# MoE phase: down projection moved one chunk further behind the up projection, with more hidden and output buffers

A Trainium2 kernel in raw Bass, reviewed for correctness before it was run.

## The reference

~~~python
import numpy as np
import jax
import jax.numpy as jnp
def _softmax(x, axis=-1):
    return jax.nn.softmax(x, axis=axis)
def _gelu(x):
    return jax.nn.gelu(x, approximate=True)
def _silu(x):
    return jax.nn.silu(x)
def _sigmoid(x):
    return jax.nn.sigmoid(x)
def _layernorm(x, axis=-1, eps=1e-05):
    m = jnp.mean(x, axis=axis, keepdims=True)
    v = jnp.var(x, axis=axis, keepdims=True)
    return (x - m) / jnp.sqrt(v + eps)
def _scatter_add(tgt, idx, src, axis=0):
    return tgt.at[idx].add(src)
def _segment_sum(src, seg, n):
    return jax.ops.segment_sum(src, seg, n)
kernel_name = 'mk_metaformer_d2_conv_nhwc256_r4_9fd320'
def setup_inputs(seed: int=0):
    np.random.seed(seed)
    _w = jnp.asarray
    def _rec_inputs():
        import jax
        import jax.numpy as jnp
        _gk = jax.random.key(seed)
        x = -0.000125 + 0.9999 * jax.random.normal(jax.random.fold_in(_gk, 1), (32, 16, 16, 64), jnp.float32)
        return x
    x = _rec_inputs()
    def _L0_conv_setup():
        import jax, jax.numpy as jnp
        import numpy as np
        WS = 8
        HEADS = 8
        HEAD_DIM = 32
        DIM = 64
        DISP = WS // 2
        NEG = float('-inf')
        def _masks():
            n = WS * WS
            m = DISP * WS
            ul = np.zeros((n, n), np.float32)
            ul[-m:, :-m] = NEG
            ul[:-m, -m:] = NEG
            lr = np.zeros((WS, WS, WS, WS), np.float32)
            lr[:, -DISP:, :, :-DISP] = NEG
            lr[:, :-DISP, :, -DISP:] = NEG
            return (jnp.asarray(ul), jnp.asarray(lr.reshape(n, n)))
        def _rel_idx():
            idx = np.array([[x, y] for x in range(WS) for y in range(WS)])
            return idx[None, :, :] - idx[:, None, :] + WS - 1
        key = jax.random.key(seed)
        ks = jax.random.split(key, 5)
        b, H, W = (32, 16, 16)
        inner = HEADS * HEAD_DIM
        return {'x': jax.random.normal(ks[0], (b, H, W, DIM), jnp.float32), 'w_qkv': jax.random.normal(ks[1], (DIM, 3 * inner), jnp.float32) / np.sqrt(DIM).astype(np.float32), 'pos_emb': jax.random.normal(ks[2], (2 * WS - 1, 2 * WS - 1), jnp.float32), 'w_out': jax.random.normal(ks[3], (inner, DIM), jnp.float32) / np.sqrt(inner).astype(np.float32), 'b_out': jax.random.normal(ks[4], (DIM,), jnp.float32)}
    _L0_conv_all = _L0_conv_setup()
    _L0_conv_in = {k: v for k, v in _L0_conv_all.items() if k in ('w_qkv', 'pos_emb', 'w_out', 'b_out')}
    del _L0_conv_all
    def _L0_ffn_setup():
        import jax, jax.numpy as jnp
        import numpy as np
        D_MODEL = 64
        N_EXPERTS = 16
        HIDDEN = 128
        SCALE = 0.02
        key = jax.random.key(seed)
        ks = jax.random.split(key, 5)
        x = jax.random.normal(ks[0], (4, 2048, D_MODEL), dtype=jnp.float32)
        gate_w = jax.random.normal(ks[1], (D_MODEL, N_EXPERTS), dtype=jnp.float32) * SCALE
        gate_b = jnp.zeros((N_EXPERTS,), dtype=jnp.float32)
        w1 = jax.random.normal(ks[2], (N_EXPERTS, D_MODEL, HIDDEN), dtype=jnp.float32) * SCALE
        w2 = jax.random.normal(ks[3], (N_EXPERTS, D_MODEL, HIDDEN), dtype=jnp.float32) * SCALE
        w3 = jax.random.normal(ks[4], (N_EXPERTS, HIDDEN, D_MODEL), dtype=jnp.float32) * SCALE
        return {'x': x, 'gate_w': gate_w, 'gate_b': gate_b, 'w1': w1, 'w2': w2, 'w3': w3}
    _L0_ffn_all = _L0_ffn_setup()
    _L0_ffn_in = {k: v for k, v in _L0_ffn_all.items() if k in ('gate_w', 'gate_b', 'w1', 'w2', 'w3')}
    del _L0_ffn_all
    def _L1_conv_setup():
        import jax, jax.numpy as jnp
        import numpy as np
        B, H, W, C = (16, 16, 16, 64)
        key = jax.random.key(seed)
        ks = jax.random.split(key, 4)
        x = jax.random.normal(ks[0], (B, H, W, C), dtype=jnp.float32)
        w1 = jax.random.normal(ks[1], (C,), dtype=jnp.float32) * C ** (-0.5)
        w2 = jax.random.normal(ks[2], (C,), dtype=jnp.float32) * C ** (-0.5)
        w3 = jax.random.normal(ks[3], (C,), dtype=jnp.float32) * C ** (-0.5)
        b1 = jnp.zeros((1,), jnp.float32)
        b2 = jnp.zeros((1,), jnp.float32)
        b3 = jnp.zeros((1,), jnp.float32)
        return {'x': x, 'w1': w1, 'b1': b1, 'w2': w2, 'b2': b2, 'w3': w3, 'b3': b3}
    _L1_conv_all = _L1_conv_setup()
    _L1_conv_in = {k: v for k, v in _L1_conv_all.items() if k in ('w1', 'b1', 'w2', 'b2', 'w3', 'b3')}
    del _L1_conv_all
    def _L1_ffn_setup():
        import jax, jax.numpy as jnp
        import numpy as np
        N_EXPERTS = 8
        TOP_K = 2
        key = jax.random.key(seed)
        ks = jax.random.split(key, 5)
        B, T, C, E, H = (8, 512, 64, 8, 682)
        scale = 1.0 / np.sqrt(C)
        return {'x': jax.random.normal(ks[0], (B, T, C), dtype=jnp.float32), 'router_w': jax.random.normal(ks[1], (E, C), dtype=jnp.float32) * scale, 'w1': jax.random.normal(ks[2], (E, H, C), dtype=jnp.float32) * scale, 'w2': jax.random.normal(ks[3], (E, C, H), dtype=jnp.float32) * (1.0 / np.sqrt(H)), 'w3': jax.random.normal(ks[4], (E, H, C), dtype=jnp.float32) * scale}
    _L1_ffn_all = _L1_ffn_setup()
    _L1_ffn_in = {k: v for k, v in _L1_ffn_all.items() if k in ('router_w', 'w1', 'w2', 'w3')}
    del _L1_ffn_all
    return {'x': x, 'L0_conv_w_qkv': _L0_conv_in['w_qkv'], 'L0_conv_pos_emb': _L0_conv_in['pos_emb'], 'L0_conv_w_out': _L0_conv_in['w_out'], 'L0_conv_b_out': _L0_conv_in['b_out'], 'L0_ffn_gate_w': _L0_ffn_in['gate_w'], 'L0_ffn_gate_b': _L0_ffn_in['gate_b'], 'L0_ffn_w1': _L0_ffn_in['w1'], 'L0_ffn_w2': _L0_ffn_in['w2'], 'L0_ffn_w3': _L0_ffn_in['w3'], 'L1_conv_w1': _L1_conv_in['w1'], 'L1_conv_b1': _L1_conv_in['b1'], 'L1_conv_w2': _L1_conv_in['w2'], 'L1_conv_b2': _L1_conv_in['b2'], 'L1_conv_w3': _L1_conv_in['w3'], 'L1_conv_b3': _L1_conv_in['b3'], 'L1_ffn_router_w': _L1_ffn_in['router_w'], 'L1_ffn_w1': _L1_ffn_in['w1'], 'L1_ffn_w2': _L1_ffn_in['w2'], 'L1_ffn_w3': _L1_ffn_in['w3']}
def reference(x, L0_conv_w_qkv, L0_conv_pos_emb, L0_conv_w_out, L0_conv_b_out, L0_ffn_gate_w, L0_ffn_gate_b, L0_ffn_w1, L0_ffn_w2, L0_ffn_w3, L1_conv_w1, L1_conv_b1, L1_conv_w2, L1_conv_b2, L1_conv_w3, L1_conv_b3, L1_ffn_router_w, L1_ffn_w1, L1_ffn_w2, L1_ffn_w3):
    import jax
    import jax.numpy as jnp
    def _L0_conv_ref(x, w_qkv, pos_emb, w_out, b_out):
        import jax, jax.numpy as jnp
        import numpy as np
        WS = 8
        HEADS = 8
        HEAD_DIM = 32
        DIM = 64
        DISP = WS // 2
        NEG = float('-inf')
        def _masks():
            n = WS * WS
            m = DISP * WS
            ul = np.zeros((n, n), np.float32)
            ul[-m:, :-m] = NEG
            ul[:-m, -m:] = NEG
            lr = np.zeros((WS, WS, WS, WS), np.float32)
            lr[:, -DISP:, :, :-DISP] = NEG
            lr[:, :-DISP, :, -DISP:] = NEG
            return (jnp.asarray(ul), jnp.asarray(lr.reshape(n, n)))
        def _rel_idx():
            idx = np.array([[x, y] for x in range(WS) for y in range(WS)])
            return idx[None, :, :] - idx[:, None, :] + WS - 1
        b, H, W, _ = x.shape
        nWH, nWW = (H // WS, W // WS)
        scale = HEAD_DIM ** (-0.5)
        x = jnp.roll(x, (-DISP, -DISP), axis=(1, 2))
        qkv = x @ w_qkv
        def to_win(t):
            t = t.reshape(b, nWH, WS, nWW, WS, HEADS, HEAD_DIM)
            t = t.transpose(0, 5, 1, 3, 2, 4, 6)
            return t.reshape(b, HEADS, nWH * nWW, WS * WS, HEAD_DIM)
        q, k, v = map(to_win, jnp.split(qkv, 3, axis=-1))
        rel = _rel_idx()
        bias = pos_emb[rel[..., 0], rel[..., 1]]
        dots = jnp.einsum('bhwid,bhwjd->bhwij', q, k) * scale + bias
        ul, lr = _masks()
        dots = dots.at[:, :, -nWW].add(ul)
        dots = dots.at[:, :, nWW - 1::nWW].add(lr)
        attn = jax.nn.softmax(dots, axis=-1)
        out = jnp.einsum('bhwij,bhwjd->bhwid', attn, v)
        out = out.reshape(b, HEADS, nWH, nWW, WS, WS, HEAD_DIM)
        out = out.transpose(0, 2, 4, 3, 5, 1, 6).reshape(b, H, W, HEADS * HEAD_DIM)
        out = out @ w_out + b_out
        return jnp.roll(out, (DISP, DISP), axis=(1, 2))
    def _L0_ffn_ref(x, gate_w, gate_b, w1, w2, w3):
        import jax, jax.numpy as jnp
        import numpy as np
        D_MODEL = 64
        N_EXPERTS = 16
        HIDDEN = 128
        SCALE = 0.02
        n_experts = w1.shape[0]
        logits = jnp.einsum('bsd,de->bse', x, gate_w) + gate_b
        probs = jax.nn.softmax(logits, axis=-1)
        top_probs, top_idx = jax.lax.top_k(probs, 2)
        top_probs = top_probs / jnp.sum(top_probs, axis=-1, keepdims=True)
        dispatch = jnp.sum(jax.nn.one_hot(top_idx, n_experts, dtype=x.dtype) * top_probs[..., None], axis=-2)
        h1 = jnp.einsum('bsd,edh->bseh', x, w1)
        h2 = jnp.einsum('bsd,edh->bseh', x, w2)
        hidden = jax.nn.silu(h1) * h2
        expert_out = jnp.einsum('bseh,eho->bseo', hidden, w3)
        return jnp.einsum('bseo,bse->bso', expert_out, dispatch)
    def _L1_conv_ref(x, w1, b1, w2, b2, w3, b3):
        import jax, jax.numpy as jnp
        import numpy as np
        B, H, W, C = (16, 16, 16, 64)
        b, h, w, c = x.shape
        n = h * w
        xf = x.reshape(b, n, c)
        x0 = jnp.einsum('bnc,c->bn', xf, w1) + b1[0]
        x1 = jnp.einsum('bnc,c->bn', xf, w2) + b2[0]
        x2 = jnp.einsum('bnc,c->bn', xf, w3) + b3[0]
        sim = x0[:, :, None] * x1[:, None, :]
        sm = jax.nn.softmax(sim, axis=1)
        feats = jnp.einsum('bn,bnm->bm', x2, sm)
        gate = jax.nn.sigmoid(feats).reshape(b, h, w, 1)
        return gate * x
    def _L1_ffn_ref(x, router_w, w1, w2, w3):
        import jax, jax.numpy as jnp
        import numpy as np
        N_EXPERTS = 8
        TOP_K = 2
        B, T, C = x.shape
        flat = x.reshape(-1, C)
        logits = flat @ router_w.T
        probs = jax.nn.softmax(logits, axis=-1)
        topk_probs, topk_idx = jax.lax.top_k(probs, TOP_K)
        topk_probs = topk_probs / (jnp.sum(topk_probs, axis=-1, keepdims=True) + 1e-09)
        onehot = jax.nn.one_hot(topk_idx, N_EXPERTS, dtype=flat.dtype)
        gates = jnp.einsum('nk,nke->ne', topk_probs, onehot)
        h1 = jnp.einsum('nc,ehc->neh', flat, w1)
        h3 = jnp.einsum('nc,ehc->neh', flat, w3)
        h = jax.nn.silu(h1) * h3
        y = jnp.einsum('neh,ech->nec', h, w2)
        out = jnp.einsum('ne,nec->nc', gates, y)
        return out.reshape(B, T, C)
    def _gn(v, G=32, eps=1e-05):
        B_, H_, W_, C_ = v.shape
        g = v.reshape(B_, H_, W_, G, C_ // G)
        m = jnp.mean(g, axis=(1, 2, 4), keepdims=True)
        s = jnp.var(g, axis=(1, 2, 4), keepdims=True)
        return ((g - m) / jnp.sqrt(s + eps)).reshape(v.shape)
    def _ln_c(v, eps=1e-06):
        m = jnp.mean(v, axis=-1, keepdims=True)
        s = jnp.var(v, axis=-1, keepdims=True)
        return (v - m) / jnp.sqrt(s + eps)
    def _ln_t(v, eps=1e-05):
        m = jnp.mean(v, axis=-1, keepdims=True)
        s = jnp.var(v, axis=-1, keepdims=True)
        return (v - m) / jnp.sqrt(s + eps)
    def _to_tokens(v):
        B_, H_, W_, C_ = v.shape
        return v.reshape(B_, H_ * W_, C_)
    def _from_tokens(t, like):
        return t.reshape(like.shape)
    x = x + _L0_conv_ref(_ln_c(x), L0_conv_w_qkv, L0_conv_pos_emb, L0_conv_w_out, L0_conv_b_out)
    t = _to_tokens(x)
    t = t + _L0_ffn_ref(_ln_t(t), L0_ffn_gate_w, L0_ffn_gate_b, L0_ffn_w1, L0_ffn_w2, L0_ffn_w3)
    x = _from_tokens(t, x)
    x = x + _L1_conv_ref(_ln_c(x), L1_conv_w1, L1_conv_b1, L1_conv_w2, L1_conv_b2, L1_conv_w3, L1_conv_b3)
    t = _to_tokens(x)
    t = t + _L1_ffn_ref(_ln_t(t), L1_ffn_router_w, L1_ffn_w1, L1_ffn_w2, L1_ffn_w3)
    x = _from_tokens(t, x)
    return x
_drawn_inputs = setup_inputs
def setup_inputs(seed=0):
    import zlib
    import numpy as np
    out = dict(_drawn_inputs(seed))
    spreads = {'L0_ffn_gate_b': (0.0, 0.8)}
    factors = {'L0_ffn_gate_w': 8.0,
     'L0_ffn_w1': 8.0,
     'L0_ffn_w2': 8.0,
     'L0_ffn_w3': 8.0,
     'L1_conv_w1': 7.948,
     'L1_conv_w2': 7.198}
    for name, (base, spread) in spreads.items():
        noise = np.random.default_rng([zlib.crc32(name.encode()), seed]).standard_normal(out[name].shape)
        drawn = base * np.exp(spread * noise) if base else spread * noise
        out[name] = jnp.asarray(drawn.astype(out[name].dtype))
    for name, factor in factors.items():
        out[name] = (out[name] * factor).astype(out[name].dtype)
    return out
~~~

## The kernel before

This version passed the check below.

Parts that the change does not touch are left out, as marked.

~~~python
from contextlib import ExitStack
import concourse.bass as bass
from concourse import mybir
F32 = mybir.dt.float32
F32R = mybir.dt.float32r
U32 = mybir.dt.uint32
ALU = mybir.AluOpType
ACT = mybir.ActivationFunctionType
AX = mybir.AxisListType
P = 128
C = 64
IMAGES = 32
WIN = 64
HEADS, HEAD_DIM = 8, 32
INNER = HEADS * HEAD_DIM
TILES = IMAGES * 2
UNIT = 4
UNITS = TILES // UNIT
SCALE = HEAD_DIM ** -0.5
class Signal:
    def __init__(self, ctx, nc, name, per):
        self.sem, self.per = ctx.enter_context(nc.semaphore(name)), per
# ... lines 23 to 29 left out
def attention_phase(nc, mem, ins, X):
    ctx = ExitStack()
    with ctx:
        def sb(name, shape, dt=F32):
            return ctx.enter_context(nc.sbuf_tensor(name, shape, dt))
        def pb(name):
            return ctx.enter_context(nc.psum_tensor(name, [P, 512], F32))
# ... lines 37 to 65 left out
        ot_sb = sb("ot_sb", [P, 4, 2, WIN])
        xt_ps, u_ps, v_ps = pb("xt_ps"), [pb("u_ps0"), pb("u_ps1")], pb("v_ps")
        s_ps = [pb("s_ps0"), pb("s_ps1")]
        pt_ps = [pb("pt_ps0"), pb("pt_ps1")]
        spare = sig("spare", 0)
        loaded = sig("loaded", 0)
# ... lines 72 to 99 left out
        LOADS = [(X, "x"), (b_out, "b_out2"), (wq_t, "wq_t"), (wk_t2, "wk_t2"), (wv_blk, "wv_blk"),
# ... lines 101 to 118 left out
        with nc.Block() as block:
            @block.tensor
            def _(pe):
                for g in range(2):
                    for h in range(4):
                        head = 4 * g + h
                        last = nc.tensor.matmul(u_ps[g][:, h * C:(h + 1) * C],
                                                wk_t2[:, head * 2 * C:(head + 1) * 2 * C],
                                                wq_t[:, head * C:(head + 1) * C], start=True, stop=True)
                    last.then_inc(a_made.sem, 1)
            @block.vector
            def _(dve):
# ... lines 131 to 173 left out
        def pe_front(pe, n, i, part):
            if part == 0:
                pe.wait_ge(xn_done.sem, xn_done.count(n))
                pe.wait_ge(v_kept.sem, v_kept.count(n - 1))
                nc.tensor.transpose(xt_ps[:, 0:P], xn[i][:], ident[:]).then_inc(xt_done.sem, 1)
            if part in (1, 4):
                u = part // 4
                pe.wait_ge(xt_kept.sem, xt_kept.count(n))
                pe.wait_ge(v_kept.sem, v_kept.count(n - 1))
                nc.tensor.matmul((v_ps, xt_ps)[u][:], xt_twice[i][:, u].rearrange("p a t -> p (a t)"),
                                 wv_blk[:], start=True, stop=True).then_inc(v_done.sem, 1)
            if part in (2, 3):
                g = part - 2
                pe.wait_ge(u_kept.sem, u_kept.count(n - 1, g + 1))
                for h in range(4):
                    last = nc.tensor.matmul(u_ps[g][:, h * P:(h + 1) * P], a_blk[:, 4 * g + h], xt[i][:],
                                            start=True, stop=True)
                last.then_inc(u_done.sem, 1)
            if part in (5, 6):
                u = part - 5
                pe.wait_ge(u_kept.sem, u_kept.count(n))
                pe.wait_ge(on_done.sem, on_done.count(n - 1))
                nc.tensor.matmul(s_ps[u][:], xq_blk[i][:, u], u_sb[:, :, u * WIN:(u + 1) * WIN],
                                 start=True, stop=True).then_inc(s_done.sem, 1)
        def pe_back(pe, n, i, part):
            if part in (0, 1):
# ... lines 200 to 203 left out
                for g in range(4):
                    last = nc.tensor.transpose(pt_ps[u][:, g * P:(g + 1) * P],
                                               prob[i][u][:, g * P:(g + 1) * P], ident[:])
                last.then_inc(pt_done.sem, 1)
            if part in (2, 3):
                u = part - 2
# ... lines 210 to 212 left out
                for g in range(4):
                    last = nc.tensor.matmul(
                        s_ps[u][:].rearrange("p (v g d) -> p v g d", v=2, g=4)[:, :, g],
                        pt_sb[u][:, g * P:(g + 1) * P], v_blk[i][u][:, :, g], start=True, stop=True)
                last.then_inc(o_done.sem, 1)
            if part == 4:
                pe.wait_ge(on_done.sem, on_done.count(n))
                for u in range(2):
                    for half in range(2):
                        last = nc.tensor.transpose(pt_ps[0][:, (2 * u + half) * P:(2 * u + half + 1) * P],
                                                   on_sb[u][:, half * P:(half + 1) * P], ident[:])
                last.then_inc(ot_done.sem, 1)
            if part == 5:
                pe.wait_ge(ot_kept.sem, ot_kept.count(n))
                for v in range(2):
                    for half in range(2):
                        last = nc.tensor.matmul(pt_ps[1][:, v * C:(v + 1) * C],
                                                ot_sb[:, 2 * half + v].rearrange("p u t -> p (u t)"),
                                                w_out[:, half], start=half == 0, stop=half == 1)
                last.then_inc(y_done.sem, 1)
        def act_keep_u(act, n, g):
            act.wait_ge(u_done.sem, u_done.count(n, g + 1))
# ... lines 235 to 253 left out
        def dve_keep_xt(dve, n, i):
# ... lines 255 to 261 left out
            for v in range(2):
                rows = slice(v * C, (v + 1) * C)
                last = nc.vector.tensor_copy(xq_blk[i][rows, :, v * WIN:(v + 1) * WIN], src[rows])
                last.then_inc(xt_kept.sem, 1 + v)
        def dve_keep_v(dve, n, i, u):
            dve.wait_ge(v_done.sem, v_done.count(n, u + 1))
# ... lines 268 to 373 left out
        with nc.Block() as block:
            @block.tensor
            def _(pe):
                pe_step(pe, 0, 0, None, 1)
                pe_step(pe, 1, 1, 0, 0)
                pe_step(pe, 2, 0, 1, 1)
                with nc.tensor.Fori(1, IMAGES // 2 - 1) as k:
                    pe_step(pe, 2 * k + 1, 1, 2 * k, 0)
                    pe_step(pe, 2 * k + 2, 0, 2 * k + 1, 1)
# ... lines 383 to 418 left out
class Front:
    def __init__(self, nc, ctx, mem, X, prefix, eps):
        def sb(name, shape, dt=F32):
            return ctx.enter_context(nc.sbuf_tensor(prefix + name, shape, dt))
        def sig(name, per):
            return Signal(ctx, nc, prefix + name, per)
        self.nc, self.mem, self.X, self.eps = nc, mem, X, mem[eps]
        self.stats = sb("stats", [P, UNIT, 6])
        self.mean_var = sb("mean_var", [P, UNIT, 2])
        self.var_eps, self.minus_mean = sb("var_eps", [P, UNIT]), sb("minus_mean", [P, UNIT])
        self.rstd, self.shift = sb("rstd", [P, UNIT]), sb("shift", [P, UNIT])
        self.xn = [sb(f"xn{i}", [P, UNIT, 2, C]) for i in range(2)]
        self.stack = [sb(f"stack{i}", [P, UNIT * P], F32R) for i in range(2)]
        self.xt_ps = ctx.enter_context(nc.psum_tensor(prefix + "xt_ps", [P, UNIT * P], F32))
        self.stats_done = sig("stats_done", 2 * UNIT)
        self.rstd_done = sig("rstd_done", 4)
        self.xn_done = sig("xn_done", UNIT)
        self.xt_done = sig("xt_done", 1)
        self.hi_done = sig("hi_done", 1)
        self.stack_done = sig("stack_done", 1)
        self.xn_free = self.xt_done
        self.stack_free = None
    def dve_stats(self, dve, n):
        dve.wait_ge(self.rstd_done.sem, self.rstd_done.count(n - 1))
        x = columns(self.X, n, UNIT * C)
        for t in range(UNIT):
            self.nc.vector.bn_stats(self.stats[:, t], x[:, t * C:(t + 1) * C]).then_inc(self.stats_done.sem, 1)
    def dve_mean_var(self, dve, n):
        for t in range(UNIT):
            self.nc.vector.bn_aggr(self.mean_var[:, t], self.stats[:, t]).then_inc(self.stats_done.sem, 1)
    def pool_rstd(self, pool, n):
        nc, mem = self.nc, self.mem
        pool.wait_ge(self.stats_done.sem, self.stats_done.count(n))
        nc.gpsimd.tensor_tensor(self.var_eps[:], self.mean_var[:, :, 1], self.eps[:], ALU.add
                                ).then_inc(self.rstd_done.sem, 1)
        pool.wait_ge(self.xn_done.sem, self.xn_done.count(n - 1))
        nc.gpsimd.tensor_tensor(self.minus_mean[:], self.mean_var[:, :, 0], mem["minus_one"][:], ALU.mult
                                ).then_inc(self.rstd_done.sem, 1)
        pool.wait_ge(self.rstd_done.sem, self.rstd_done.count(n, 1))
        nc.gpsimd.tensor_tensor(self.rstd[:], self.var_eps[:], mem["minus_half"][:], ALU.pow
                                ).then_inc(self.rstd_done.sem, 1)
        pool.wait_ge(self.rstd_done.sem, self.rstd_done.count(n, 3))
        nc.gpsimd.tensor_tensor(self.shift[:], self.minus_mean[:], self.rstd[:], ALU.mult
                                ).then_inc(self.rstd_done.sem, 1)
    def act_norm(self, act, n, i):
        act.wait_ge(self.rstd_done.sem, self.rstd_done.count(n))
        act.wait_ge(self.xn_free.sem, self.xn_free.count(n - 2))
        x = columns(self.X, n, UNIT * C)
        for t in range(UNIT):
            self.nc.scalar.activation(self.xn[i][:, t], x[:, t * C:(t + 1) * C].unsqueeze(1).to_broadcast([P, 2, C]),
                                      ACT.Identity, scale=self.rstd[:, t:t + 1], bias=self.shift[:, t:t + 1]
                                      ).then_inc(self.xn_done.sem, 1)
    def pe_transpose(self, pe, n, i):
        pe.wait_ge(self.xn_done.sem, self.xn_done.count(n))
        pe.wait_ge(self.stack_done.sem, self.stack_done.count(n - 1))
        for t in range(UNIT):
            last = self.nc.tensor.transpose(self.xt_ps[:, t * P:(t + 1) * P],
                                            self.xn[i][:, t].rearrange("p a c -> p (a c)"), self.mem["ident"][:])
        last.then_inc(self.xt_done.sem, 1)
    def act_hi(self, act, n, i):
        act.wait_ge(self.xt_done.sem, self.xt_done.count(n))
        act.wait_ge(self.stack_free.sem, self.stack_free.count(n - 2))
        self.nc.scalar.activation(self.stack[i][:], self.xt_ps[:], ACT.Copy).then_inc(self.hi_done.sem, 1)
    def dve_lo(self, dve, n, i):
        dve.wait_ge(self.hi_done.sem, self.hi_done.count(n))
        self.nc.vector.tensor_tensor(self.stack[i][C:P], self.xt_ps[C:P], self.stack[i][C:P].bitcast(F32),
                                     ALU.subtract).then_inc(self.stack_done.sem, 1)
def split_weights(nc, ctx, prefix, pairs):
    with ExitStack() as inner:
        parts = []
        for name, src, hi, lo, width in pairs:
            raw = inner.enter_context(nc.sbuf_tensor(prefix + name + "_raw", list(hi.shape), F32))
            for at in range(0, hi.shape[1], width):
                parts.append((raw, src, hi, lo, slice(at, at + width),
                              inner.enter_context(nc.semaphore(f"{prefix}{name}_loaded{at}"))))
        hi_done = inner.enter_context(nc.semaphore(prefix + "w_hi_done"))
        with nc.Block() as block:
            @block.sync
            def _(sp):
                for raw, src, hi, lo, part, loaded in parts:
                    sp.dma_start(raw[:, part], src[:, part]).then_inc(loaded, 16)
            @block.scalar
            def _(act):
                for raw, src, hi, lo, part, loaded in parts:
                    act.wait_ge(loaded, 16)
                    nc.scalar.activation(hi[:, part], raw[:, part], ACT.Copy).then_inc(hi_done, 1)
            @block.vector
            def _(dve):
                for k, (raw, src, hi, lo, part, loaded) in enumerate(parts):
                    dve.wait_ge(hi_done, k + 1)
                    nc.vector.tensor_tensor(lo[:, part], raw[:, part], hi[:, part].bitcast(F32), ALU.subtract)
def moe_phase(nc, mem, ins, X, prefix, experts, chunks, hidden, guard):
    with ExitStack() as ctx:
        def sb(name, shape, dt=F32):
            return ctx.enter_context(nc.sbuf_tensor(prefix + name, shape, dt))
        def pb(name, cols=512):
            return ctx.enter_context(nc.psum_tensor(prefix + name, [P, 512], F32))
        def sig(name, per=1):
            return Signal(ctx, nc, prefix + name, per)
        E, J = experts, experts * chunks
        front = Front(nc, ctx, mem, X, prefix, "eps5")
        w_up_hi, w_up_lo = (sb(f"w_up_{x}", [P, J * 2 * hidden], F32R) for x in ("hi", "lo"))
        router_hi, router_lo = (sb(f"router_{x}", [P, E], F32R) for x in ("hi", "lo"))
        w_down = sb("w_down", [hidden, J, C])
        router_bias = sb("router_bias", [P, E])
        number = sb("number", [P, E])
        spare = sig("spare", 0)
        loaded = sig("loaded")
        with nc.Block() as block:
            @block.sync
            def _(sp):
                for tile, name in [(w_down, "w_down"), (router_bias, "router_bias"), (number, "number")]:
                    sp.dma_start(tile[:], ins[prefix + name]).then_inc(loaded.sem, 16)
                sp.wait_ge(loaded.sem, 48)
        split_weights(nc, ctx, prefix, [
            ("router", ins[prefix + "router"], router_hi, router_lo, E),
            ("w_up", ins[prefix + "w_up"], w_up_hi, w_up_lo, 2 * chunks * hidden)])
        logit = sb("logit", [P, UNIT, E])
        top = sb("top", [P, UNIT, 8])
        top_at = sb("top_at", [P, UNIT, 8], U32)
        top_at_f = sb("top_at_f", [P, UNIT, 2])
        below = sb("below", [P, UNIT])
        e_second = sb("e_second", [P, UNIT])
        shifted = sb("shifted", [P, UNIT, E])
        e_all = sb("e_all", [P, UNIT, E])
        e_sum = sb("e_sum", [P, UNIT])
        denom = sb("denom", [P, UNIT])
        gate = sb("gate", [P, 2, UNIT])
        chosen = sb("chosen", [P, 2, UNIT, E])
        gates = [sb(f"gates{i}", [P, UNIT, E]) for i in range(2)]
        silu = [sb(f"silu{i}", [hidden, UNIT * P]) for i in range(2)]
        h_sb = [sb(f"h_sb{i}", [hidden, UNIT * P]) for i in range(2)]
        scaled = [sb(f"scaled{i}", [P, UNIT, C]) for i in range(2)]
        router_ps = pb("router_ps")
        h_ps = [[pb(f"h{m}_ps{i}") for i in range(2)] for m in range(2)]
        y_ps = [pb("y_ps")]
        logits_done = sig("logits_done")
        logit_kept = sig("logit_kept")
        top_done = sig("top_done", 2 * UNIT)
        gate_a = sig("gate_a", 2)
        gate_e = sig("gate_e", 2)
        gate_b = sig("gate_b", 7)
        gates_done = sig("gates_done", 4)
        h_done = sig("h_done", 2 * J)
        silu_done = sig("silu_done", J)
        h_kept = sig("h_kept", J)
        y_done = sig("y_done", J)
        y_scaled = sig("y_scaled", E)
        x_added = sig("x_added", E)
        front.stack_free = h_done
        def pe_router(pe, n, i):
            pe.wait_ge(front.stack_done.sem, front.stack_done.count(n))
            pe.wait_ge(logit_kept.sem, logit_kept.count(n - 1))
            for t in range(UNIT):
                for w in (router_lo, router_hi):
                    last = nc.tensor.matmul(router_ps[:, t * E:(t + 1) * E], front.stack[i][:, t * P:(t + 1) * P],
                                            w[:], start=w is router_lo, stop=w is router_hi)
            last.then_inc(logits_done.sem, 1)
        def dve_top(dve, n):
            dve.wait_ge(logits_done.sem, logits_done.count(n))
            nc.vector.tensor_tensor(logit[:], router_ps[:, 0:UNIT * E].rearrange("p (t e) -> p t e", t=UNIT),
                                    router_bias[:].unsqueeze(1).to_broadcast([P, UNIT, E]), ALU.add
                                    ).then_inc(logit_kept.sem, 1)
            dve.wait_ge(logit_kept.sem, logit_kept.count(n))
            stand_alone(dve, spare)
            for t in range(UNIT):
                nc.vector.max(top[:, t], logit[:, t]).then_inc(top_done.sem, 1)
            dve.wait_ge(top_done.sem, top_done.count(n, UNIT))
            nc.vector.tensor_tensor(below[:], top[:, :, 1], top[:, :, 0], ALU.subtract).then_inc(gate_a.sem, 1)
            nc.vector.tensor_tensor(shifted[:], logit[:], top[:, :, 0:1].to_broadcast([P, UNIT, E]),
                                    ALU.subtract).then_inc(gate_a.sem, 1)
            for t in range(UNIT):
                nc.vector.max_index(top_at[:, t], top[:, t], logit[:, t]).then_inc(top_done.sem, 1)
        def act_gate(act, n):
            act.wait_ge(gate_a.sem, gate_a.count(n))
            nc.scalar.activation(e_second[:], below[:], ACT.Exp).then_inc(gate_e.sem, 1)
            nc.scalar.activation(e_all[:], shifted[:], ACT.Exp).then_inc(gate_e.sem, 1)
        def dve_gate(dve, n, i):
            dve.wait_ge(gate_e.sem, gate_e.count(n))
            nc.vector.tensor_reduce(e_sum[:], e_all[:], axis=AX.X, op=ALU.add).then_inc(gate_b.sem, 1)
            dve.wait_ge(gate_b.sem, gate_b.count(n, 1))
            nc.vector.tensor_scalar(denom[:], e_sum[:], guard, 1.0, ALU.mult, ALU.add).then_inc(gate_b.sem, 1)
            dve.wait_ge(gate_b.sem, gate_b.count(n, 2))
            nc.vector.tensor_tensor(denom[:], denom[:], e_second[:], ALU.add).then_inc(gate_b.sem, 1)
            dve.wait_ge(gate_b.sem, gate_b.count(n, 3))
            nc.vector.reciprocal(gate[:, 0], denom[:]).then_inc(gate_b.sem, 1)
            nc.vector.tensor_copy(top_at_f[:], top_at[:, :, 0:2]).then_inc(gate_b.sem, 1)
            dve.wait_ge(gate_b.sem, gate_b.count(n, 5))
            nc.vector.tensor_tensor(gate[:, 1], gate[:, 0], e_second[:], ALU.mult).then_inc(gate_b.sem, 1)
            for k in range(2):
                nc.vector.tensor_tensor(chosen[:, k], number[:].unsqueeze(1).to_broadcast([P, UNIT, E]),
                                        top_at_f[:, :, k:k + 1].to_broadcast([P, UNIT, E]), ALU.is_equal
                                        ).then_inc((gate_b if k == 0 else gates_done).sem, 1)
            dve.wait_ge(gates_done.sem, gates_done.count(n, 1))
            for k in range(2):
                nc.vector.tensor_tensor(chosen[:, k], chosen[:, k],
                                        gate[:, k].unsqueeze(2).to_broadcast([P, UNIT, E]), ALU.mult
                                        ).then_inc(gates_done.sem, 1)
            dve.wait_ge(gates_done.sem, gates_done.count(n, 3))
            dve.wait_ge(y_scaled.sem, y_scaled.count(n - 2))
            nc.vector.tensor_tensor(gates[i][:], chosen[:, 0], chosen[:, 1], ALU.add).then_inc(gates_done.sem, 1)
        def pe_up(pe, n, i, j):
            if j == 0:
                pe.wait_ge(front.stack_done.sem, front.stack_done.count(n))
            for m in range(2):
                if m == 0:
                    pe.wait_ge(silu_done.sem, silu_done.count(n, j - 1))
                else:
                    pe.wait_ge(h_kept.sem, h_kept.count(n, j - 1))
                cols = slice((2 * j + m) * hidden, (2 * j + m + 1) * hidden)
                nc.tensor.matmul(h_ps[m][j % 2][0:hidden], w_up_lo[:, cols], front.stack[i][:], start=True, stop=False)
                nc.tensor.matmul(h_ps[m][j % 2][0:hidden], w_up_hi[:, cols], front.stack[i][:], start=False, stop=True
                                 ).then_inc(h_done.sem, 1)
        def act_silu(act, n, j):
            act.wait_ge(h_done.sem, h_done.count(n, 2 * j + 1))
            act.wait_ge(h_kept.sem, h_kept.count(n, j - 1))
            nc.scalar.activation(silu[j % 2][:], h_ps[0][j % 2][0:hidden], ACT.Silu).then_inc(silu_done.sem, 1)
        def dve_hidden(dve, n, j):
            dve.wait_ge(h_done.sem, h_done.count(n, 2 * j + 2))
            dve.wait_ge(silu_done.sem, silu_done.count(n, j + 1))
            dve.wait_ge(y_done.sem, y_done.count(n, j - 1))
            nc.vector.tensor_tensor(h_sb[j % 2][:], h_ps[1][j % 2][0:hidden], silu[j % 2][:], ALU.mult
                                    ).then_inc(h_kept.sem, 1)
        def pe_down(pe, n, j):
            e, c = divmod(j, chunks)
            pe.wait_ge(h_kept.sem, h_kept.count(n, j + 1))
            if c == 0:
                pe.wait_ge(y_scaled.sem, y_scaled.count(n, e))
            for t in range(UNIT):
                last = nc.tensor.matmul(y_ps[0][:, t * C:(t + 1) * C], h_sb[j % 2][:, t * P:(t + 1) * P], w_down[:, j],
                                        start=c == 0 and t == 0, stop=c == chunks - 1, skip_group_check=True)
            last.then_inc(y_done.sem, 1)
        def dve_scale(dve, n, i, e):
            if e == 0:
                dve.wait_ge(gates_done.sem, gates_done.count(n))
            dve.wait_ge(y_done.sem, y_done.count(n, (e + 1) * chunks))
            dve.wait_ge(x_added.sem, x_added.count(n, e - 1))
            nc.vector.tensor_tensor(scaled[e % 2][:], y_ps[0][:, 0:UNIT * C].rearrange("p (t c) -> p t c", t=UNIT),
                                    gates[i][:, :, e:e + 1].to_broadcast([P, UNIT, C]), ALU.mult
                                    ).then_inc(y_scaled.sem, 1)
        def pool_add(pool, n, e):
            pool.wait_ge(x_added.sem, x_added.count(n, e))
            pool.wait_ge(y_scaled.sem, y_scaled.count(n, e + 1))
            stand_alone(pool, spare)
            x = columns(X, n, UNIT * C)
            nc.gpsimd.tensor_tensor(x, x, scaled[e % 2][:].rearrange("p t c -> p (t c)"), ALU.add
                                    ).then_inc(x_added.sem, 1)
        at = [1, 2, 4, 6, 8, 10] if J < 40 else [1, 3, 8, 12, 16, 20]
        def pe_step(pe, n, i, after):
            for j in range(J + 1):
                if j < J:
                    pe_up(pe, n, i, j)
                if j > 0:
                    pe_down(pe, n, j - 1)
                if after is not None and j == at[2]:
                    front.pe_transpose(pe, after, 1 - i)
                if after is not None and j == at[3]:
                    pe_router(pe, after, 1 - i)
        def act_step(act, n, i, after):
            for j in range(J):
                act_silu(act, n, j)
                if after is not None and j == at[1]:
                    front.act_norm(act, after, 1 - i)
                if after is not None and j == at[2]:
                    front.act_hi(act, after, 1 - i)
                if after is not None and j == at[4]:
                    act_gate(act, after)
        def dve_step(dve, n, i, after):
            for j in range(J + 1):
                if j < J:
                    dve_hidden(dve, n, j)
                if j > 0 and j % chunks == 0:
                    dve_scale(dve, n, i, j // chunks - 1)
                if after is not None and j == at[0] - 1:
                    front.dve_stats(dve, after)
                if after is not None and j == at[0]:
                    dve.wait_ge(h_kept.sem, h_kept.count(n, at[0] + 1))
                    stand_alone(dve, spare)
                    front.dve_mean_var(dve, after)
                if after is not None and j == at[2]:
                    front.dve_lo(dve, after, 1 - i)
                if after is not None and j == at[3]:
                    dve_top(dve, after)
                if after is not None and j == at[5]:
                    dve_gate(dve, after, 1 - i)
        def pool_step(pool, n, after):
            for e in range(E):
                if after is not None and e == 0:
                    front.pool_rstd(pool, after)
                pool_add(pool, n, e)
        with nc.Block() as block:
            @block.tensor
            def _(pe):
                front.pe_transpose(pe, 0, 0)
                pe_router(pe, 0, 0)
                pe_step(pe, 0, 0, 1)
                pe_step(pe, 1, 1, 2)
                pe_step(pe, 2, 0, 3)
                with nc.tensor.Fori(1, UNITS // 2 - 1) as k:
                    pe_step(pe, 2 * k + 1, 1, 2 * k + 2)
                    pe_step(pe, 2 * k + 2, 0, 2 * k + 3)
                pe_step(pe, UNITS - 1, 1, None)
            @block.scalar
            def _(act):
                front.act_norm(act, 0, 0)
                front.act_hi(act, 0, 0)
                act_gate(act, 0)
                act_step(act, 0, 0, 1)
                act_step(act, 1, 1, 2)
                act_step(act, 2, 0, 3)
                with nc.scalar.Fori(1, UNITS // 2 - 1) as k:
                    act_step(act, 2 * k + 1, 1, 2 * k + 2)
                    act_step(act, 2 * k + 2, 0, 2 * k + 3)
                act_step(act, UNITS - 1, 1, None)
            @block.vector
            def _(dve):
                front.dve_stats(dve, 0)
                dve.wait_ge(front.stats_done.sem, front.stats_done.count(0, UNIT))
                front.dve_mean_var(dve, 0)
                front.dve_lo(dve, 0, 0)
                dve_top(dve, 0)
                dve_gate(dve, 0, 0)
                dve_step(dve, 0, 0, 1)
                dve_step(dve, 1, 1, 2)
                dve_step(dve, 2, 0, 3)
                with nc.vector.Fori(1, UNITS // 2 - 1) as k:
                    dve_step(dve, 2 * k + 1, 1, 2 * k + 2)
                    dve_step(dve, 2 * k + 2, 0, 2 * k + 3)
                dve_step(dve, UNITS - 1, 1, None)
            @block.gpsimd
            def _(pool):
                front.pool_rstd(pool, 0)
                pool_step(pool, 0, 1)
                pool_step(pool, 1, 2)
                pool_step(pool, 2, 3)
                with nc.gpsimd.Fori(1, UNITS // 2 - 1) as k:
                    pool_step(pool, 2 * k + 1, 2 * k + 2)
                    pool_step(pool, 2 * k + 2, 2 * k + 3)
                pool_step(pool, UNITS - 1, None)
def mixing_phase(nc, mem, ins, X):
    with ExitStack() as ctx:
        def sb(name, shape, dt=F32):
            return ctx.enter_context(nc.sbuf_tensor("mx_" + name, shape, dt))
        def pb(name):
            return ctx.enter_context(nc.psum_tensor("mx_" + name, [P, 512], F32))
        def sig(name, per=1):
            return Signal(ctx, nc, "mx_" + name, per)
        N = 2 * P
        front = Front(nc, ctx, mem, X, "mx_", "eps6")
        w_hi, w_lo = sb("w_hi", [P, 2 * P + 2], F32R), sb("w_lo", [P, 2 * P + 2], F32R)
        b = sb("b", [P, 3])
        loaded = sig("loaded")
        with nc.Block() as block:
            @block.sync
            def _(sp):
                sp.dma_start(b[:], ins["mx_b"]).then_inc(loaded.sem, 16)
                sp.wait_ge(loaded.sem, 16)
        split_weights(nc, ctx, "mx_", [("w", ins["mx_w"], w_hi, w_lo, 2 * P + 2)])
        x0, x2 = [sb(f"x0{i}", [P, 2, N]) for i in range(2)], [sb(f"x2{i}", [P, 2, N]) for i in range(2)]
        x1 = sb("x1", [P, 2, 2])
        most, least = sb("most", [P, 2]), sb("least", [P, 2])
        by_most, by_least = sb("by_most", [P, 2, 2]), sb("by_least", [P, 2, 2])
        bias = sb("bias", [P, 2, 2])
        weight = [sb(f"weight{i}", [P, N]) for i in range(2)]
        product = sb("product", [P, N])
        den, num, feats = sb("den", [P, UNIT]), sb("num", [P, UNIT]), sb("feats", [P, UNIT])
        e_minus, gate = sb("e_minus", [P, UNIT]), sb("gate", [P, UNIT])
        x0_ps, x2_ps, x1_ps = pb("x0_ps"), pb("x2_ps"), pb("x1_ps")
        spare = sig("spare", 0)
        up_done = sig("up_done", 3)
        x0_kept = sig("x0_kept")
        x2_kept = sig("x2_kept")
        x1_kept = sig("x1_kept")
        bound = sig("bound", 6)
        weighted = sig("weighted", UNIT)
        summed = sig("summed", UNIT)
        feats_done = sig("feats_done", 2)
        e_done = sig("e_done")
        gate_done = sig("gate_done", 2)
        x_added = sig("x_added", UNIT)
        front.stack_free = up_done
        front.xn_free = x_added
        def pe_up(pe, n, i):
            pe.wait_ge(front.stack_done.sem, front.stack_done.count(n))
            pe.wait_ge(x2_kept.sem, x2_kept.count(n - 1))
            pe.wait_ge(x0_kept.sem, x0_kept.count(n - 1))
            pe.wait_ge(x1_kept.sem, x1_kept.count(n - 1))
            for k, bank in enumerate((x0_ps, x2_ps)):
                cols = slice(k * P, (k + 1) * P)
                nc.tensor.matmul(bank[:], w_lo[:, cols], front.stack[i][:], start=True, stop=False)
                nc.tensor.matmul(bank[:], w_hi[:, cols], front.stack[i][:], start=False, stop=True
                                 ).then_inc(up_done.sem, 1)
            for t in range(UNIT):
                tokens = front.stack[i][:, t * P:(t + 1) * P]
                nc.tensor.matmul(x1_ps[:, 2 * t:2 * t + 2], tokens, w_lo[:, 2 * P:], start=True, stop=False)
                last = nc.tensor.matmul(x1_ps[:, 2 * t:2 * t + 2], tokens, w_hi[:, 2 * P:], start=False, stop=True)
            last.then_inc(up_done.sem, 1)
        def act_keep(act, n, i):
            act.wait_ge(up_done.sem, up_done.count(n, 1))
# ... lines 818 to 905 left out
        with nc.Block() as block:
            @block.tensor
            def _(pe):
                front.pe_transpose(pe, 0, 0)
                pe_step(pe, 0, 0, 1)
                pe_step(pe, 1, 1, 2)
                pe_step(pe, 2, 0, 3)
                with nc.tensor.Fori(1, UNITS // 2 - 1) as k:
                    pe_step(pe, 2 * k + 1, 1, 2 * k + 2)
                    pe_step(pe, 2 * k + 2, 0, 2 * k + 3)
# ... lines 916 to 947 left out
PHASES = 4
def build(nc, ins, out):
    ctx = ExitStack()
    with ctx:
        X = ctx.enter_context(nc.sbuf_tensor("X", [P, TILES * C], F32))
        mem = {"ident": ctx.enter_context(nc.sbuf_tensor("ident_sb", [P, P], F32))}
        for name in ("minus_half", "minus_one", "eps6", "eps5"):
            mem[name] = ctx.enter_context(nc.sbuf_tensor(name, [P, UNIT], F32))
        attention_phase(nc, mem, ins, X)
        if PHASES > 1:
            moe_phase(nc, mem, ins, X, "m0_", experts=16, chunks=1, hidden=128, guard=0.0)
        if PHASES > 2:
            mixing_phase(nc, mem, ins, X)
        if PHASES > 3:
            moe_phase(nc, mem, ins, X, "m1_", experts=8, chunks=6, hidden=114, guard=1e-9)
        stored = ctx.enter_context(nc.semaphore("stored"))
        with nc.Block() as block:
# ... lines 965 to 975 left out
def lay_out(v, np):
# ... lines 977 to 979 left out
    a["b_out2"] = np.tile(v["L0_conv_b_out"], (P, 2))
    a["wq_t"] = w_q.reshape(C, HEADS, HEAD_DIM).transpose(2, 1, 0).reshape(HEAD_DIM, HEADS * C)
    k_t = w_k.reshape(C, HEADS, HEAD_DIM).transpose(2, 1, 0)
    a["wk_t2"] = np.tile(k_t, (1, 1, 2)).reshape(HEAD_DIM, HEADS * 2 * C)
# ... lines 984 to 991 left out
    a["rel_bias"] = np.tile(rel, (2, 1))
# ... lines 993 to 997 left out
    a["m0_w_up"] = np.tile(up.transpose(2, 1, 0, 3).reshape(C, -1), (2, 1))
    a["m0_w_down"] = v["L0_ffn_w3"].transpose(1, 0, 2)
    a["m0_router"] = np.tile(v["L0_ffn_gate_w"], (2, 1))
    a["m0_router_bias"] = np.tile(v["L0_ffn_gate_b"], (P, 1))
    a["m0_number"] = np.tile(np.arange(16, dtype=np.float32), (P, 1))
    cols = [np.tile(v[f"L1_conv_w{k}"][:, None], (2, w)) for k, w in ((1, P), (3, P), (2, 2))]
    a["mx_w"] = np.concatenate(cols, 1)
    a["mx_b"] = np.tile(np.concatenate([v["L1_conv_b1"], v["L1_conv_b2"], v["L1_conv_b3"]]), (P, 1))
# ... lines 1006 to 1008 left out
    a["m1_w_up"] = np.tile(up.reshape(C, -1), (2, 1))
# ... lines 1010 to 1012 left out
    a["m1_router"] = np.tile(v["L1_ffn_router_w"].T, (2, 1))
    a["m1_router_bias"] = np.zeros((P, 8), np.float32)
    a["m1_number"] = np.tile(np.arange(8, dtype=np.float32), (P, 1))
    return {k: np.ascontiguousarray(x) for k, x in a.items()}
def kernel(**inputs):
# ... lines 1018 to 1022 left out
    ins = {k: nc.dram_tensor("in_" + k, a.shape, F32, kind="ExternalInput").ap() for k, a in arrays.items()}
    out = nc.dram_tensor("out", (P, TILES * C), F32, kind="ExternalOutput").ap()
# ... lines 1025 to 1028 left out
~~~

## The change

The change deepens the software pipeline of `moe_phase`, so that the tensor engine issues the up projections of chunks j-1 and j before the down projection of chunk j-2. This gives the SiLU and the gating multiply a whole extra step to finish before their product is needed. The hidden buffers grow from two to four and the down-projection accumulator gets a second PSUM bank, alternating by expert. The loops of the tensor and vector engines run one trip longer to drain the extra stage.

~~~diff
--- before.py
+++ after.py
@@ -546,13 +546,13 @@
         gate = sb("gate", [P, 2, UNIT])
         chosen = sb("chosen", [P, 2, UNIT, E])
         gates = [sb(f"gates{i}", [P, UNIT, E]) for i in range(2)]
         silu = [sb(f"silu{i}", [hidden, UNIT * P]) for i in range(2)]
-        h_sb = [sb(f"h_sb{i}", [hidden, UNIT * P]) for i in range(2)]
+        h_sb = [sb(f"h_sb{i}", [hidden, UNIT * P]) for i in range(4)]
         scaled = [sb(f"scaled{i}", [P, UNIT, C]) for i in range(2)]
         router_ps = pb("router_ps")
         h_ps = [[pb(f"h{m}_ps{i}") for i in range(2)] for m in range(2)]
-        y_ps = [pb("y_ps")]
+        y_ps = [pb(f"y_ps{i}") for i in range(2)]
         logits_done = sig("logits_done")
         logit_kept = sig("logit_kept")
         top_done = sig("top_done", 2 * UNIT)
         gate_a = sig("gate_a", 2)
@@ -644,17 +644,17 @@
             pe.wait_ge(h_kept.sem, h_kept.count(n, j + 1))
             if c == 0:
                 pe.wait_ge(y_scaled.sem, y_scaled.count(n, e))
             for t in range(UNIT):
-                last = nc.tensor.matmul(y_ps[0][:, t * C:(t + 1) * C], h_sb[j % 2][:, t * P:(t + 1) * P], w_down[:, j],
+                last = nc.tensor.matmul(y_ps[e % 2][:, t * C:(t + 1) * C], h_sb[j % 4][:, t * P:(t + 1) * P], w_down[:, j],
                                         start=c == 0 and t == 0, stop=c == chunks - 1, skip_group_check=True)
             last.then_inc(y_done.sem, 1)
         def dve_scale(dve, n, i, e):
             if e == 0:
                 dve.wait_ge(gates_done.sem, gates_done.count(n))
             dve.wait_ge(y_done.sem, y_done.count(n, (e + 1) * chunks))
             dve.wait_ge(x_added.sem, x_added.count(n, e - 1))
-            nc.vector.tensor_tensor(scaled[e % 2][:], y_ps[0][:, 0:UNIT * C].rearrange("p (t c) -> p t c", t=UNIT),
+            nc.vector.tensor_tensor(scaled[e % 2][:], y_ps[e % 2][:, 0:UNIT * C].rearrange("p (t c) -> p t c", t=UNIT),
                                     gates[i][:, :, e:e + 1].to_broadcast([P, UNIT, C]), ALU.mult
                                     ).then_inc(y_scaled.sem, 1)
         def pool_add(pool, n, e):
             pool.wait_ge(x_added.sem, x_added.count(n, e))
@@ -664,13 +664,13 @@
             nc.gpsimd.tensor_tensor(x, x, scaled[e % 2][:].rearrange("p t c -> p (t c)"), ALU.add
                                     ).then_inc(x_added.sem, 1)
         at = [1, 2, 4, 6, 8, 10] if J < 40 else [1, 3, 8, 12, 16, 20]
         def pe_step(pe, n, i, after):
-            for j in range(J + 1):
+            for j in range(J + 2):
                 if j < J:
                     pe_up(pe, n, i, j)
-                if j > 0:
-                    pe_down(pe, n, j - 1)
+                if j > 1:
+                    pe_down(pe, n, j - 2)
                 if after is not None and j == at[2]:
                     front.pe_transpose(pe, after, 1 - i)
                 if after is not None and j == at[3]:
                     pe_router(pe, after, 1 - i)
@@ -683,13 +683,13 @@
                     front.act_hi(act, after, 1 - i)
                 if after is not None and j == at[4]:
                     act_gate(act, after)
         def dve_step(dve, n, i, after):
-            for j in range(J + 1):
+            for j in range(J + 2):
                 if j < J:
                     dve_hidden(dve, n, j)
-                if j > 0 and j % chunks == 0:
-                    dve_scale(dve, n, i, j // chunks - 1)
+                if j > 1 and (j - 1) % chunks == 0:
+                    dve_scale(dve, n, i, (j - 1) // chunks - 1)
                 if after is not None and j == at[0] - 1:
                     front.dve_stats(dve, after)
                 if after is not None and j == at[0]:
                     dve.wait_ge(h_kept.sem, h_kept.count(n, at[0] + 1))
~~~

## The check

The check is the build for the chip, then a run in the instruction-level simulator with its race detector on. The run must end, and the outputs must be finite and agree with the reference within bounds. The ways it can end:

A. it passes
B. a data race: two accesses to the same memory (SBUF, PSUM or DRAM) that nothing orders, a PSUM bank conflict among them
C. a semaphore race: a wait that different increments can meet, or an increment or clear that is not ordered with a wait and can change what the wait sees
D. deadlock or hang: instructions wait on each other for ever, whether the build finds the cycle, the simulator stops, or the run times out
E. NaN or inf turns up in an output or on the way
F. wrong values: finite, but they differ from the reference by more than the check allows
G. a read of memory that was never written or still holds another tile's data, or an access out of bounds
H. the build refuses the kernel: no space, an operand or instruction that the hardware rules do not allow, or a check of the builder such as low-precision accumulation
I. the chip stops the program with an error

## The review, before the run

**Hidden buffers `h_sb`.** This place deserves the least trust. The list now has four tensors, and `pe_down` reads `h_sb[j % 4][:, t * P:(t + 1) * P]`. The only producer is `dve_hidden`, which no hunk touches. It still writes `nc.vector.tensor_tensor(h_sb[j % 2][:], h_ps[1][j % 2][0:hidden], ...)`.

| j | written | read |
|---|---|---|
| 0 | 0 | 0 |
| 1 | 1 | 1 |
| 2 | 0 | **2** |
| 3 | 1 | **3** |
| 4 | 0 | 0 |

Nothing in the kernel writes `h_sb[2]` or `h_sb[3]`. The first bad read is phase `m0_`, unit 0, `pe_step` trip j = 4, in `pe_down(pe, 0, 2)`. Its wait `h_kept.count(0, 3)` is met by `dve_hidden` j = 2, which stored into `h_sb[0]`. The semaphore is satisfied but the data is in another tensor.

What those bytes hold decides the symptom. `split_weights` frees its `raw` staging tensors before `logit` and the later tensors are allocated. With stack-like allocation the `m0_` staging spans about 16.4 KB per partition. The small tensors take about 2.2 KB, `silu` 4 KB and `h_sb[0..1]` 4 KB, so `h_sb[2]` starts near 10.4 KB and `h_sb[3]` ends near 14.5 KB. Both lie inside the old `w_up_raw`. The bytes belong to an earlier tensor, and a simulator that checks this refuses the read. Without that check the values would be finite stale weights and wrong output; truly untouched bytes would be NaN.

**Race on `h_sb`.** `dve_hidden` waits `y_done.count(n, j - 1)`, so downs 0..j-2 are finished before `h_sb[j % 2]` is overwritten. Down j-1 reads the other parity or a never-written tensor. No unordered pair was found. The old DMA into `raw` was waited on by `act.wait_ge(loaded, 16)` inside an earlier Block.

**Deadlock.** At trip j the tensor engine needs SiLU j-2, hidden j-2 and, for down j-2, the scale of the preceding expert.
- With chunks = 1, scale j-3 is issued at vector trip j-1.
- Hidden j needs down j-2, which follows up j on the tensor engine and does not depend on hidden j.
- With chunks = 6, scale 0 is issued at trip 7 after down 5. Down 6 waits for it at trip 8, and hidden 8 follows.
- `pe_transpose`, `act_hi`, `dve_lo` and `pe_router` at trips 4 and 6 (or 8 and 12) keep an acyclic order.

**Counts.** Downs run 0..J-1 for j = 2..J+1. Scale e is issued at j = (e+1)·chunks + 1, so the last is at trip 17 for J = 16 and trip 49 for J = 48, both inside `range(J + 2)`. Per-unit increments are unchanged: `y_done` J, `y_scaled` E.

**Output banks `y_ps`.** Writer and reader both use `e % 2`. `pe_down` still waits `y_scaled.count(n, e)`, which is stricter than two banks require. `start` is set only at c == 0, t == 0. The Trainium skill's PSUM page says this clears the written-bits of the whole bank in the written quadrants, so the other columns then overwrite as before.

**PSUM space.** `xt_ps` 1, `router_ps` 1, `h_ps` 4 and `y_ps` 2 make exactly eight banks. The attention phase also uses eight and releases them.

**SBUF space.** Four KiB more per partition fits. In `m1_` the earlier peak, with 43.8 KB of raw weights, exceeds the later working set.

**`h_ps` and `silu` reuse.** Indices and waits are unchanged and still two deep. Safe.

**Shapes and dtypes.** All four `h_sb` tensors share shape and F32. No new operand form appears.

Chances: A 1%, B 3%, C 1%, D 2%, E 10%, F 14%, G 67%, H 1%, I 1%.

Forecast: G

## The result

The version read memory that it had not written, or went out of bounds.

~~~text
RuntimeError: Attempt to read data for sbuf tensor m0_h_sb2 (id: 97) accessed memory that's potentially conflicting with
  - m0_w_up_raw (line 490, 
~~~

## The repair

A later version passed the same check. Against the failing version:

~~~diff
--- before.py
+++ after.py
@@ -630,20 +630,20 @@
                 nc.tensor.matmul(h_ps[m][j % 2][0:hidden], w_up_hi[:, cols], front.stack[i][:], start=False, stop=True
                                  ).then_inc(h_done.sem, 1)
         def act_silu(act, n, j):
             act.wait_ge(h_done.sem, h_done.count(n, 2 * j + 1))
             act.wait_ge(h_kept.sem, h_kept.count(n, j - 1))
             nc.scalar.activation(silu[j % 2][:], h_ps[0][j % 2][0:hidden], ACT.Silu).then_inc(silu_done.sem, 1)
         def dve_hidden(dve, n, j):
             dve.wait_ge(h_done.sem, h_done.count(n, 2 * j + 2))
             dve.wait_ge(silu_done.sem, silu_done.count(n, j + 1))
-            dve.wait_ge(y_done.sem, y_done.count(n, j - 1))
-            nc.vector.tensor_tensor(h_sb[j % 2][:], h_ps[1][j % 2][0:hidden], silu[j % 2][:], ALU.mult
+            dve.wait_ge(y_done.sem, y_done.count(n, j - 3))
+            nc.vector.tensor_tensor(h_sb[j % 4][:], h_ps[1][j % 2][0:hidden], silu[j % 2][:], ALU.mult
                                     ).then_inc(h_kept.sem, 1)
         def pe_down(pe, n, j):
             e, c = divmod(j, chunks)
             pe.wait_ge(h_kept.sem, h_kept.count(n, j + 1))
             if c == 0:
                 pe.wait_ge(y_scaled.sem, y_scaled.count(n, e))
             for t in range(UNIT):
                 last = nc.tensor.matmul(y_ps[e % 2][:, t * C:(t + 1) * C], h_sb[j % 4][:, t * P:(t + 1) * P], w_down[:, j],
                                         start=c == 0 and t == 0, stop=c == chunks - 1, skip_group_check=True)
~~~

## Why

The change moved `pe_down` to four hidden buffers but left their producer on two. The reader became `h_sb[j % 4][:, t * P:(t + 1) * P]`. The only writer, in `dve_hidden`, still stored into `h_sb[j % 2][:]`. For j mod 4 equal to 0 or 1 the two indices agree. For 2 and 3 they do not, and no other shown line writes `h_sb[2]` or `h_sb[3]`.

The order of events in phase `m0_`, unit 0, is as follows. The tensor engine runs `pe_down(pe, n, j - 2)` from trip j = 2.
- Trip 2 reads `h_sb[0]`, which `dve_hidden` wrote for chunk 0.
- Trip 3 reads `h_sb[1]`, written for chunk 1.
- Trip 4 runs the down projection of chunk 2. Its wait, `h_kept.count(n, j + 1)`, asks for three increments. The third comes from `dve_hidden` for chunk 2, which wrote `h_sb[0]`. The wait passes and the matmul reads `h_sb[2]`.

The message names `m0_h_sb2`, which fits this as the first bad read.

It also names `m0_w_up_raw`, the staging tensor that `split_weights` opens in its own `ExitStack` and releases before `logit` and the later tensors are allocated. For `m0_` that tensor has 16 * 2 * 128 columns of F32, which is 16 KiB per partition. The tensors from `logit` through `gates` take 2176 bytes, the two `silu` tensors 4 KiB and `h_sb[0]` with `h_sb[1]` another 4 KiB. If released space is handed out again in order, `h_sb[2]` begins about 10.4 KB in, inside the old staging area. The allocator is not shown, but the message confirms the overlap. Under that layout `h_sb[0]` and `h_sb[1]` lie over the old staging area too; they cause no complaint because they are written before they are read.

The repair's decisive line is the store into `h_sb[j % 4][:]`. Writer and reader now use the same index for every chunk, so each down projection reads the product its semaphore stands for. This cures the fault and does not merely silence the check.

The other repaired line, `y_done.count(n, j - 3)`, does not supply the missing data. Slot j % 4 was last read by down projection j - 4, so downs 0 to j - 4 must be finished, which is j - 3 increments. The old value, `j - 1`, was stricter and would also have been safe with the new index. It had tied hidden j to down j - 2, which the tensor engine issues after up j, so the extra buffers would have bought no additional run-ahead. J is 16 or 48, both multiples of 4, so the slots continue evenly from one unit to the next.

The `y_ps[e % 2]` banks, the `range(J + 2)` loops and the shifted `dve_scale` have no part in the fault. The repair keeps them unchanged, and that version passed.

The evidence does not separate the two repaired lines. Changing only the write index should be enough (not run). Returning the reader to `h_sb[j % 2]` should also work under the old wait (not run). The printed message breaks off after its first conflicting tensor, so any further names in its list are unknown.

## On a chip

Yes, it would do harm: every semaphore wait is met, and by the code alone the down projections of chunks with j mod 4 equal to 2 or 3 would multiply stale bytes, most likely old `m0_w_up_raw` weights in the first MoE phase, giving wrong outputs. That rests on the code and the tool message; no chip run is shown, and no skill page describes a chip check that would stop such a read.

## The review in hindsight

The review was right in both the cause and the letter. The deciding step was to look for the producer of the enlarged list in code that no hunk touches: "The only producer is `dve_hidden`, which no hunk touches." The table of written and read slots then showed the mismatch at j = 2.

The second step chose between G, E and F. The review noted that `split_weights` frees its `raw` tensors before `logit` and the later tensors are allocated, and added up the allocations. It placed `h_sb[2]` inside the old `w_up_raw`, so a refused read was likelier than NaN or finite wrong values. The part of the message that is printed names these two tensors.

The bank and count checks agree with the repaired version, which keeps those lines and passes. The deadlock check was made under the old `y_done` wait, which the repair loosens, so that run does not test it in full. The review did not remark that the wait `y_done.count(n, j - 1)` cancels the extra run-ahead that four buffers would allow. That concerns speed and did not affect the forecast.

## What to carry to other kernels

When a buffer list grows, search for every subscript of that list, including in functions that the diff leaves alone, and tabulate the slot written against the slot read for one full cycle of the larger modulus. A satisfied semaphore shows at most that the producer ran, not that it wrote the slot the consumer reads. When the depth changes, derive the reuse wait again: a slot j % D needs the reader of j - D to be finished, which is j - D + 1 completions where each item has one reader, the readers finish in order and each counts once. Check also that the slots carry on across units, as they do here because J is a multiple of D.
